# A change to a kernel

A Trainium2 kernel in raw Bass for eight cores. Each change is traced through the code before it is run; then its result is given, and at the end why.

## The inputs

From the reference program:

~~~python
kernel_name = 'mk_prb_d1_jaxref_2048_968005'
def setup_inputs(seed: int = 0):
    np.random.seed(seed)
    _w = jnp.asarray
    def _L0_attn_setup():
        import jax, jax.numpy as jnp
        import numpy as np
        HIDDEN = 2048
        INTER = 4096
        KCONV = 4096
        DT_RANK = 128
        SSM_N = 16
        B_SZ, SEQ = (2, 4096)
        key = jax.random.key(seed)
        ks = jax.random.split(key, 8)
        s = 0.02
        return {'hidden_states': jax.random.normal(ks[0], (B_SZ, SEQ, HIDDEN), jnp.float32), 'W_in': jax.random.normal(ks[1], (2 * INTER, HIDDEN), jnp.float32) * s, 'conv_w': jax.random.normal(ks[2], (INTER, KCONV), jnp.float32) * s, 'W_x': jax.random.normal(ks[3], (DT_RANK + 2 * SSM_N, INTER), jnp.float32) * s, 'W_dt': jax.random.normal(ks[4], (INTER, DT_RANK), jnp.float32) * s, 'b_dt': jax.random.normal(ks[5], (INTER,), jnp.float32) * s, 'D': jnp.ones((INTER,), jnp.float32), 'W_out': jax.random.normal(ks[6], (HIDDEN, INTER), jnp.float32) * s}
    _L0_attn_in = _L0_attn_setup()
    def _L0_ffn_setup():
        import jax, jax.numpy as jnp
        import numpy as np
        B, P = (32, 256)
        DIMS = [2048, 4096, 4096, 2048]
        key = jax.random.key(seed)
        ks = jax.random.split(key, 7)
        def lin(k, fan_out, fan_in):
            s = 1.0 / np.sqrt(fan_in)
            return jax.random.uniform(k, (fan_out, fan_in), jnp.float32, -s, s)
        return {'classifier_input': jax.random.normal(ks[0], (B, P, DIMS[0]), jnp.float32), 'W1': lin(ks[1], DIMS[1], DIMS[0]), 'b1': jax.random.uniform(ks[2], (DIMS[1],), jnp.float32, -0.02, 0.02), 'W2': lin(ks[3], DIMS[2], DIMS[1]), 'b2': jax.random.uniform(ks[4], (DIMS[2],), jnp.float32, -0.02, 0.02), 'W3': lin(ks[5], DIMS[3], DIMS[2]), 'b3': jax.random.uniform(ks[6], (DIMS[3],), jnp.float32, -0.02, 0.02)}
    _L0_ffn_in = _L0_ffn_setup()
    _d = {
        "L0_attn_hidden_states": _L0_attn_in["hidden_states"],
        "L0_attn_W_in": _L0_attn_in["W_in"],
        "L0_attn_conv_w": _L0_attn_in["conv_w"],
        "L0_attn_W_x": _L0_attn_in["W_x"],
        "L0_attn_W_dt": _L0_attn_in["W_dt"],
        "L0_attn_b_dt": _L0_attn_in["b_dt"],
        "L0_attn_D": _L0_attn_in["D"],
        "L0_attn_W_out": _L0_attn_in["W_out"],
        "L0_ffn_W1": _L0_ffn_in["W1"],
        "L0_ffn_b1": _L0_ffn_in["b1"],
        "L0_ffn_W2": _L0_ffn_in["W2"],
        "L0_ffn_b2": _L0_ffn_in["b2"],
        "L0_ffn_W3": _L0_ffn_in["W3"],
        "L0_ffn_b3": _L0_ffn_in["b3"],
    }
    _x0 = _d["L0_attn_hidden_states"]
    _d["L0_attn_hidden_states"] = jax.random.normal(jax.random.fold_in(jax.random.key(seed), 1), (1, 8192, 2048), dtype=_x0.dtype)
    del _x0
    return _d
~~~

## The kernel

This version passes the check below.

~~~python
import numpy as np
import ml_dtypes
from contextlib import ExitStack
import concourse.bass as bass
import concourse.mybir as mybir
from concourse.bass_utils import run_bass_kernel_spmd
F32 = mybir.dt.float32
F16 = mybir.dt.float16
BF16 = mybir.dt.bfloat16
AF = mybir.ActivationFunctionType
ALU = mybir.AluOpType
HID = 2048
INTER = 4096
SEQ = 8192
N_CORES = 8
TC = SEQ // N_CORES
NT = TC // 128
TH = 512
NPAIR = 16
NCH = 4
CW = 256
NRING = 7
BLK = {"11": 0, "22": 1, "12": 2, "21": 3}
FM = [
    dict(w="WX", nk=8, kind="copy", dst="X1S", src=None),
    dict(w="WZ", nk=8, kind="silu", dst="ZS", src=None),
    dict(w="W1", nk=8, kind="relu", bcol=0, dst="H1S", src=None),
    dict(w="WC", nk=16, kind="gate", dst="GS", src="X1S"),
    dict(w="W2", nk=16, kind="relu", bcol=32, dst="H2S", src="H1S"),
]
TM = [
    dict(w="WO", src="GS"),
    dict(w="W3", src="H2S"),
]
class Ctr:
    def __init__(self, name):
        self.name = name
        self.v = 0
        self.h = None
class Line:
    def __init__(self):
        self.ops = []
        self.met = {}
    def need(self, *toks):
        for t in toks:
            if t is None:
                continue
            c, v = t
            if self.met.get(c, 0) < v:
                self.met[c] = v
                self.ops.append(lambda e, c=c, v=v: e.wait_ge(c.h, v))
    def do(self, fn, c=None, n=1):
        if c is None:
            self.ops.append(fn)
            return None
        c.v += n
        self.ops.append(lambda e: fn(e).then_inc(c.h, n))
        return (c, c.v)
def build_program():
    nc = bass.Bass("TRN2", target_bir_lowering=False)
    dram = {}
    def din(name, shape, dt):
        dram[name] = nc.dram_tensor(name, shape, dt, kind="ExternalInput")
    din("X", [TC, HID], F32)
    for st in FM:
        din(st["w"], [128, NPAIR * 4 * st["nk"] * 128], F16)
    for st in TM:
        din(st["w"], [128, NCH * 4 * 16 * CW], F16)
    din("CONST", [128, 97], F32)
    din("IDH", [128, 128], BF16)
    din("BB3", [128, HID], F32)
    dram["OUT"] = nc.dram_tensor("OUT", [TC, HID], F32, kind="ExternalOutput")
    for name in ("X1S", "ZS", "H1S", "GS", "H2S"):
        dram[name] = nc.dram_tensor(name, [128, 4 * 16 * TH], BF16, kind="Internal")
    sp, pool, pe, dve, act = Line(), Line(), Line(), Line(), Line()
    ctrs = []
    def ctr(name):
        c = Ctr(name)
        ctrs.append(c)
        return c
    c_pe, c_act, c_dve, c_pool = ctr("pe"), ctr("act"), ctr("dve"), ctr("pool")
    c_wr = [ctr(f"wr{i}") for i in range(12)]
    c_wo = [ctr(f"wo{i}") for i in range(9)]
    c_xl = [ctr(f"xl{i}") for i in range(NT)]
    c_k = [ctr(f"k{i}") for i in range(2)]
    c_st = [ctr(f"st{i}") for i in range(3)]
    c_zl = [ctr(f"zl{i}") for i in range(3)]
    c_fl = [ctr(f"fl{i}") for i in range(7)]
    c_hl = [ctr(f"hl{i}") for i in range(4)]
    c_bx = [ctr(f"bx{i}") for i in range(2)]
    c_b3 = ctr("b3")
    c_rs = [ctr(f"rs{i}") for i in range(NRING)]
    with ExitStack() as ctx:
        def sb(name, cols, dt):
            return ctx.enter_context(nc.sbuf_tensor(name, [128, cols], dt))
        sF = sb("sF", 7 * 8192, BF16)
        sW = sb("sW", 9 * 4096, F16)
        sM = sb("sM", 5120, F32)
        sST = sb("sST", NT * 32, F32)
        sCN = sb("sCN", 97, F32)
        sID = sb("sID", 128, BF16)
        ps = [ctx.enter_context(nc.psum_tensor(f"ps{b}", [128, 512], F32)) for b in range(8)]
        for c in ctrs:
            c.h = ctx.enter_context(nc.semaphore(c.name))
        def f_at(slot, dt=BF16, lo=0, n=8192):
            ap = sF[:, slot * 8192 + lo:slot * 8192 + lo + n]
            return ap if dt == BF16 else ap.bitcast(dt)
        def f_f32(slot, half):
            return sF[:, slot * 8192 + half * 4096:slot * 8192 + (half + 1) * 4096].bitcast(F32)
        def e_buf(i):
            return sM[:, i * 512:(i + 1) * 512]
        def fbuf(i):
            return sM[:, 1024 + i * 512:1024 + (i + 1) * 512]
        def stg(i, q=None):
            ap = sM[:, 2048 + i * 1024:2048 + (i + 1) * 1024].bitcast(BF16)
            return ap if q is None else ap[:, q * 512:(q + 1) * 512]
        def ring(i):
            return sM[:, 1024 + i * 512:1024 + (i + 1) * 512]
        def b3_at(half):
            c0 = 1024 + NRING * 512 + half * CW
            return sM[:, c0:c0 + CW].unsqueeze(1).broadcast_to([128, 2, CW])
        def by_tiles(ap):
            return ap.rearrange("p (b i) -> p b i", b=2)
        tk_cn = act.do(lambda e: e.dma_start(sCN[:], dram["CONST"][:]), c_k[0], 16)
        tk_id = act.do(lambda e: e.dma_start(sID[:], dram["IDH"][:]), c_k[1], 16)
        def xt(j):
            if j < 6:
                return f_f32(4 + j // 2, j % 2)
            return sW[:, (j - 2) * 4096:(j - 1) * 4096].bitcast(F32)
        def xtm(j):
            return sM[:, (j % 4) * 1024:(j % 4 + 1) * 1024].bitcast(BF16)
        tk_x = {}
        tk_norm = {}
        def load_x(j):
            tk_x[j] = sp.do(lambda e: e.dma_start(xt(j), dram["X"][j * 128:(j + 1) * 128, :]),
                            c_xl[j], 16)
        pairs = [(si, p) for si in range(len(FM)) for p in range(NPAIR)]
        NG = len(pairs)
        gran = [None] * 18
        tk_wr = {}
        raw_at = {}
        def raw_base(g):
            nk = FM[pairs[g][0]]["nk"]
            return (g % 6) * 4096 if nk == 8 else ((g - 48) % 3) * 8192
        holder = [None] * 12
        next_w = [0]
        def load_ready(upto, ahead):
            while next_w[0] < min(NG, upto + 1 + ahead):
                g = next_w[0]
                n4 = 4 * FM[pairs[g][0]]["nk"] * 128
                places = range(raw_base(g) // 2048, (raw_base(g) + n4) // 2048)
                if any(holder[x] is not None and holder[x] > upto for x in places):
                    return
                load_w(g)
                for x in places:
                    holder[x] = g
                next_w[0] += 1
        def load_w(g):
            si, p = pairs[g]
            st = FM[si]
            nk = st["nk"]
            n = nk * 128
            base = raw_base(g)
            raw_at[g] = base
            g0, gn = base // 2048, 4 * n // 2048
            ci = 2 * (base // 4096)
            toks = [None, None]
            for a in ((1, 0) if g == 0 else (0, 1)):
                sp.need(*[gran[x] for x in range(g0 + a * gn // 2, g0 + (a + 1) * gn // 2)])
                c0 = (p * 4 + 2 * a) * n
                toks[a] = sp.do(
                    lambda e, a=a, c0=c0, base=base, n=n, w=st["w"]:
                    e.dma_start(sW[:, base + 2 * a * n:base + (2 * a + 2) * n],
                                dram[w][:, c0:c0 + 2 * n]),
                    c_wr[ci + a], 16)
            tk_wr[g] = toks
        def w_at(g, m):
            n = FM[pairs[g][0]]["nk"] * 128
            if m in (3, 7, 6, 4):
                c0 = raw_at[g] + {3: 0, 7: 1, 6: 2, 4: 3}[m] * n
            else:
                c0 = 24576 + (g % 2) * 6144 + {5: 0, 2: 1, 1: 2}[m] * 2048
            return c0, n
        tk_w = {}
        def w_op(line, c, out, a, b, sub):
            return line.do(lambda e: e.tensor_tensor(out, a, b, ALU.subtract if sub else ALU.add), c)
        def w_sum(g, m):
            c0, n = w_at(g, m)
            raw = [sW[:, raw_at[g] + i * n:raw_at[g] + (i + 1) * n] for i in range(4)]
            out = sW[:, c0:c0 + n]
            a, b, sub = {5: (0, 1, False), 2: (2, 3, False), 1: (0, 3, False),
                         6: (2, 0, True), 7: (1, 3, True)}[m]
            dve.need(tk_wr[g][0] if m == 5 else None, tk_wr[g][1] if m != 5 else None)
            if m in (5, 2, 1):
                dve.need(gran[c0 // 2048])
            else:
                dve.need(tk_w[(g, {6: 2, 7: 5}[m])], tk_w[(g, 1)])
            tk_w[(g, m)] = w_op(dve, c_dve, out, raw[a], raw[b], sub)
        form = {}
        form_tok = {}
        rawblk = {}
        def f_sum(si, m, out, a, b, sub, dt, nchunk, n, toks):
            got = []
            w = n // nchunk
            for i in range(nchunk):
                dve.need(*toks)
                o, x, y = (v[:, i * w:(i + 1) * w] for v in (out, a, b))
                got.append(w_op(dve, c_dve, o, x, y, sub))
            form[(si, m)] = out
            form_tok[(si, m)] = got
        tk_pe = {}
        def product(key, si, m, bank, g, extra):
            st = FM[si]
            nk = st["nk"]
            c0, _ = w_at(g, m)
            rhs = form[(si, m)]
            ftok = form_tok[(si, m)]
            per = nk // len(ftok)
            if m in (3, 4):
                pe.need(tk_wr[g][0 if m == 3 else 1])
            else:
                pe.need(tk_w[(g, m)])
            pe.need(*extra)
            first = m in (5, 2, 1)
            for k in range(nk):
                if k % per == 0:
                    pe.need(ftok[k // per])
                last = k == nk - 1
                def mm(e, k=k, st0=(first and k == 0), last=last):
                    return e.matmul(ps[bank][:], sW[:, c0 + k * 128:c0 + (k + 1) * 128],
                                    rhs[:, k * TH:(k + 1) * TH], start=st0, stop=last,
                                    skip_group_check=True)
                tk = pe.do(mm, c_pe if last else None)
            tk_pe[key] = tk
        for j in range(NT):
            load_x(j)
        load_ready(-1, 4)
        tk_rstd, tk_evac, bank_tok = {}, {}, {}
        EVB = [4, 5, 6, 7]
        evac_of = {}
        ev_n = [0]
        def stats_dve(j):
            sbase = j * 32
            dve.need(tk_x[j])
            for q in range(4):
                t = dve.do(lambda e, q=q: e.bn_stats(sST[:, sbase + q * 6:sbase + q * 6 + 6],
                                                     xt(j)[:, q * 512:(q + 1) * 512]), c_dve)
            dve.need(t)
            return dve.do(lambda e: e.bn_aggr(sST[:, sbase + 24:sbase + 26],
                                              sST[:, sbase:sbase + 24]), c_dve)
        def rstd_act(j, tok):
            sbase = j * 32
            act.need(tok, tk_cn)
            t = act.do(lambda e: e.activation(sST[:, sbase + 26:sbase + 27], sST[:, sbase + 25:sbase + 26],
                                              AF.Ln, bias=sCN[:, 96:97], scale=1.0), c_act)
            act.need(t)
            tk_rstd[j] = act.do(lambda e: e.activation(sST[:, sbase + 27:sbase + 28],
                                                       sST[:, sbase + 26:sbase + 27],
                                                       AF.Exp, bias=0.0, scale=-0.5), c_act)
        def norm(j, line, c):
            sbase = j * 32
            line.need(tk_rstd[j], tk_x[j])
            if j >= 4:
                line.need(tk_tr[j - 4])
            tk_norm[j] = line.do(lambda e: e.tensor_scalar(
                xtm(j), xt(j), sST[:, sbase + 24:sbase + 25], sST[:, sbase + 27:sbase + 28],
                ALU.subtract, ALU.mult), c)
        def negmean_dve(j):
            sbase = j * 32
            dve.need(tok_a[j])
            tk_neg[j] = dve.do(lambda e: e.tensor_scalar(
                sST[:, sbase + 29:sbase + 30], sST[:, sbase + 24:sbase + 25], -1.0, None, ALU.mult), c_dve)
        def nmr_act(j):
            sbase = j * 32
            act.need(tk_rstd[j], tk_neg[j])
            tk_nmr[j] = act.do(lambda e: e.activation(
                sST[:, sbase + 28:sbase + 29], sST[:, sbase + 29:sbase + 30], AF.Copy, bias=0.0,
                scale=sST[:, sbase + 27:sbase + 28]), c_act)
        def norm_act(j):
            sbase = j * 32
            act.need(tk_nmr[j], tk_x[j])
            if j >= 4:
                act.need(tk_tr[j - 4])
            tk_norm[j] = act.do(lambda e: e.activation(
                xtm(j), xt(j), AF.Identity, bias=sST[:, sbase + 28:sbase + 29],
                scale=sST[:, sbase + 27:sbase + 28]), c_act)
        tok_a = {}
        tk_nmr = {}
        tk_neg = {}
        tk_tr = {}
        tr_tok = {}
        def transposes(j):
            pe.need(tk_norm[j], tk_id)
            for q in ((0, 1) if j < 4 else (1, 0)):
                b = EVB[ev_n[0] % 4]
                pe.need(bank_tok.get(b))
                view = ps[b][:].bitcast(BF16)
                for kk in range(8):
                    k = q * 8 + kk
                    tok = pe.do(lambda e, k=k, kk=kk, view=view: e.transpose(
                        view[:, kk * 128:(kk + 1) * 128],
                        xtm(j)[:, k * 128:(k + 1) * 128], sID[:]), c_pe if kk == 7 else None)
                tr_tok[(j, q)] = (b, tok)
                ev_n[0] += 1
            tk_tr[j] = tok
        XN = {"22": (0, 0), "11": (0, 4096), "12": (2, 0), "21": (2, 4096)}
        def evac_tr(j, q, line):
            b, tok = tr_tok[(j, q)]
            blk = f"{q + 1}{j // 4 + 1}"
            s, lo = XN[blk]
            dst = f_at(s, F16, lo, 4096).rearrange("p (k t) -> p k t", k=8)[:, :, (j % 4) * 128:(j % 4 + 1) * 128]
            src = ps[b][:].bitcast(BF16).rearrange("p (k t) -> p k t", k=8)
            if line is dve:
                dve.need(tok)
                t = dve.do(lambda e: e.tensor_copy(dst, src), c_dve)
            else:
                act.need(tok)
                t = act.do(lambda e: e.activation(dst, src, AF.Copy, bias=0.0, scale=1.0), c_act)
            bank_tok[b] = evac_of[(j, q)] = t
            tk_evac.setdefault(blk, []).append(t)
        xn = {b: f_at(s, F16, lo, 4096) for b, (s, lo) in XN.items()}
        OUT1, OUT3, OUT4 = f_at(3, F16, 0, 4096), f_at(1, F16, 0, 4096), f_at(1, F16, 4096, 4096)
        def by_tile(ap, t):
            return ap.rearrange("p (k t) -> p k t", k=8)[:, :, t * 128:(t + 1) * 128]
        def tile_form(m, t):
            out, a, b, sub = {1: (OUT1, "11", "22", False), 3: (OUT3, "12", "22", True)}[m]
            dve.need(evac_of[(t, 0)] if m == 1 else evac_of[(t + 4, 0)], evac_of[(t + 4, 1)])
            tok = w_op(dve, c_dve, by_tile(out, t), by_tile(xn[a], t), by_tile(xn[b], t), sub)
            form[(0, m)], form_tok[(0, m)] = out, [tok]
        def S(j):
            tok_a[j] = stats_dve(j)
        def N(j):
            norm(j, dve, c_dve)
        def N_act(j):
            nmr_act(j)
            norm_act(j)
        def R(j):
            rstd_act(j, tok_a[j])
        def E(j, q, line=act):
            evac_tr(j, q, line)
        S(0)
        R(0)
        S(1)
        R(1)
        N(0)
        transposes(0)
        S(2)
        negmean_dve(2)
        N(1)
        transposes(1)
        E(0, 0)
        E(0, 1)
        R(2)
        N_act(2)
        transposes(2)
        S(3)
        R(3)
        E(1, 0)
        E(1, 1)
        S(4)
        negmean_dve(4)
        N(3)
        transposes(3)
        R(4)
        N_act(4)
        S(5)
        E(2, 0)
        E(2, 1)
        transposes(4)
        R(5)
        E(3, 0)
        E(3, 1)
        S(6)
        N(5)
        transposes(5)
        R(6)
        E(4, 1)
        E(4, 0)
        S(7)
        N(6)
        E(5, 1)
        R(7)
        E(5, 0, dve)
        transposes(6)
        w_sum(0, 2)
        for si in range(3):
            form[(si, 2)], form_tok[(si, 2)] = xn["11"], [tk_evac["11"][-1]]
        product((0, 2), 0, 2, 1, 0, [])
        N(7)
        transposes(7)
        E(6, 1)
        E(7, 1)
        gran[8] = gran[9] = tk_norm[6]
        gran[10] = gran[11] = tk_norm[7]
        load_ready(-1, 5)
        w_sum(0, 5)
        w_sum(1, 2)
        E(6, 0, dve)
        w_sum(1, 5)
        for si in range(3):
            form[(si, 5)], form_tok[(si, 5)] = xn["22"], [tk_evac["22"][-1]]
        E(7, 0, dve)
        for t in range(4):
            tile_form(1, t)
        w_sum(0, 1)
        product((0, 5), 0, 5, 0, 0, [])
        product((1, 2), 0, 2, 4, 1, [bank_tok[4]])
        product((1, 5), 0, 5, 3, 1, [])
        for t in range(4):
            tile_form(3, t)
        def early_forms():
            f_sum(0, 4, OUT4, xn["21"], xn["11"], True, F16, 2, 4096, [tk_evac["21"][-1], tk_evac["11"][-1]])
        def late_forms():
            f_sum(0, 6, xn["12"], xn["12"], xn["11"], False, F16, 2, 4096,
                  [form_tok[(0, 3)][-1], tk_evac["12"][-1]])
            f_sum(0, 7, xn["21"], xn["21"], xn["22"], False, F16, 2, 4096, [form_tok[(0, 4)][-1]])
            for si in (1, 2):
                for m in (1, 3, 4, 6, 7):
                    form[(si, m)], form_tok[(si, m)] = form[(0, m)], form_tok[(0, m)]
        tk_xc = {}
        def x_copy(j):
            rows = slice(j * 128, (j + 1) * 128)
            tk_xc[j] = act.do(lambda e: e.dma_start(dram["OUT"][rows, :], dram["X"][rows, :]), c_bx[j % 2], 16)
        tk_s2, tk_d, tk_e, tk_c22, tk_c11 = {}, {}, {}, {}, {}
        tk_o = {}
        tk_store = {}
        tk_z = {}
        stored = {}
        bank_a, bank_b, bank_c = {}, {}, {}
        def banks(g):
            s = g % 2
            return 3 * s, 3 * s + 1, 3 * s + 2
        def snap_b(g):
            _, b, _ = banks(g)
            act.need(tk_pe[(g, 2)], tk_c11.get(g - 2), tk_o.get((g - 2, "11")), tk_c22.get(g - 2))
            tk_s2[g] = act.do(lambda e: e.activation(e_buf(g % 2), ps[b][:], AF.Copy, bias=0.0, scale=1.0), c_act)
        def make_d(g):
            a, _, _ = banks(g)
            dve.need(tk_s2[g], tk_pe[(g, 5)])
            tk_d[g] = dve.do(lambda e: e.tensor_tensor(e_buf(g % 2), ps[a][:], e_buf(g % 2), ALU.add), c_dve)
        def make_e(g):
            _, _, c = banks(g)
            dve.need(tk_d[g], tk_pe[(g, 1)])
            tk_e[g] = dve.do(lambda e: e.tensor_tensor(e_buf(g % 2), ps[c][:], e_buf(g % 2), ALU.subtract), c_dve)
        def bias_of(st, p, half):
            col = st["bcol"] + half * 16 + p
            return sCN[:, col:col + 1]
        def d_of(p, half):
            return sCN[:, 64 + half * 16 + p:65 + half * 16 + p]
        def free_stage(line, g):
            line.need(tk_store.get(g - 3))
        def emit_final(g, blk, src, tok):
            si, p = pairs[g]
            st = FM[si]
            half = int(blk[0]) - 1
            dst = stg(g % 3, BLK[blk])
            kind = st["kind"]
            if kind == "gate":
                dve.need(tok, tk_z[g])
                tk_o[(g, blk)] = dve.do(lambda e: e.scalar_tensor_tensor(
                    dst, src, d_of(p, half), dst, ALU.mult, ALU.mult), c_dve)
                return
            act.need(tok)
            free_stage(act, g)
            if kind == "copy":
                fn = lambda e: e.activation(dst, src, AF.Copy, bias=0.0, scale=1.0)
            elif kind == "silu":
                fn = lambda e: e.activation(dst, src, AF.Silu, bias=0.0, scale=1.0)
            else:
                fn = lambda e: e.activation(dst, src, AF.Relu, bias=bias_of(st, p, half), scale=1.0)
            tk_o[(g, blk)] = act.do(fn, c_act)
        def close(g, m):
            a, b, _ = banks(g)
            si, p = pairs[g]
            direct = FM[si]["kind"] == "copy"
            blk = "22" if m == 6 else "11"
            bank = a if m == 6 else b
            dve.need(tk_pe[(g, m)], tk_e[g])
            if direct:
                free_stage(dve, g)
                out = stg(g % 3, BLK[blk])
            elif m == 6:
                dve.need(tk_o.get((g - 2, "22")))
                out = fbuf(g % 2)
            else:
                out = e_buf(g % 2)
            t = dve.do(lambda e: e.tensor_tensor(out, ps[bank][:], e_buf(g % 2), ALU.add), c_dve)
            (tk_c22 if m == 6 else tk_c11)[g] = t
            if direct:
                tk_o[(g, blk)] = t
            else:
                emit_final(g, blk, out, t)
        def store_pair(g):
            si, p = pairs[g]
            d = dram[FM[si]["dst"]][:, :].rearrange("p (b k t) -> p b k t", b=4, k=16)[:, :, p, :]
            pool.need(*[tk_o[(g, b)] for b in BLK])
            tk_store[g] = pool.do(
                lambda e: e.dma_start(d, stg(g % 3).rearrange("p (b t) -> p b t", b=4)), c_st[g % 3], 16)
            stored[FM[si]["dst"]] = [tk_store[x] for x in range(max(0, g - 2), g + 1)]
        def load_z(g):
            si, p = pairs[g]
            s = dram["ZS"][:, :].rearrange("p (b k t) -> p b k t", b=4, k=16)[:, :, p, :]
            pool.need(tk_store.get(g - 3), *stored["ZS"])
            tk_z[g] = pool.do(
                lambda e: e.dma_start(stg(g % 3).rearrange("p (b t) -> p b t", b=4), s), c_zl[g % 3], 16)
        SLOT = {3: {5: 4, 2: 5, 1: 0, 6: 6, 7: 3, 3: 1, 4: 2}}
        def follow(cur):
            return {5: cur[5], 2: cur[2], 1: cur[1], 6: cur[3], 7: cur[4], 3: cur[6], 4: cur[7]}
        for s in (4, 5, 6):
            SLOT[s] = follow(SLOT[s - 1])
        SRC = {3: "X1S", 4: "H1S", 5: "GS", 6: "H2S"}
        LAND = {"22": 5, "11": 2, "12": 6, "21": 7}
        tk_raw = {}
        def load_blk(s, blk, toks, q=pool):
            slot = SLOT[s][LAND[blk]]
            c = c_fl[slot] if q is pool else c_hl[BLK[blk]]
            q.need(*toks)
            q.need(*stored[SRC[s]])
            o = BLK[blk] * 8192
            tk_raw[(s, blk)] = q.do(lambda e: e.dma_start(f_at(slot), dram[SRC[s]][:, o:o + 8192]),
                                       c, 16)
        def new_forms(s, m, toks=()):
            def at(x):
                return f_at(SLOT[s][LAND[x]])
            if m in (5, 2):
                blk = {5: "22", 2: "11"}[m]
                form[(s, m)], form_tok[(s, m)] = at(blk), [tk_raw[(s, blk)]]
                return
            a, b, sub = {1: ("11", "22", False), 3: ("12", "22", True), 4: ("21", "11", True),
                         6: ("12", "11", False), 7: ("21", "22", False)}[m]
            need = [tk_raw[(s, a)], tk_raw[(s, b)], *toks]
            if m == 6:
                need.append(form_tok[(s, 3)][-1])
            if m == 7:
                need.append(form_tok[(s, 4)][-1])
            f_sum(s, m, f_at(SLOT[s][m]), at(a), at(b), sub, BF16, 4, 8192, need)
        def phase_a(g, between=None):
            si, _ = pairs[g]
            a, b, c = banks(g)
            if g > 1:
                product((g, 5), si, 5, a, g, [tk_c22.get(g - 2)])
                product((g, 2), si, 2, b, g, [tk_c11.get(g - 2), tk_s2.get(g - 2)])
            if between is not None:
                phase_c(between)
            product((g, 1), si, 1, c, g, [tk_e.get(g - 2)])
            n = FM[si]["nk"] * 128
            for m in (5, 2, 1):
                gran[w_at(g, m)[0] // 2048] = tk_pe[(g, m)]
        def phase_b(g):
            si, _ = pairs[g]
            a, b, _ = banks(g)
            product((g, 3), si, 3, a, g, [tk_d[g]])
            product((g, 4), si, 4, b, g, [tk_s2[g]])
        def phase_c(g):
            si, _ = pairs[g]
            a, b, _ = banks(g)
            product((g, 6), si, 6, a, g, [tk_o[(g, "12")]])
            product((g, 7), si, 7, b, g, [tk_o[(g, "21")]])
            n4 = 4 * FM[si]["nk"] * 128
            for x in range(raw_at[g] // 2048, (raw_at[g] + n4) // 2048):
                gran[x] = tk_pe[(g, 7)]
        def is_last(g):
            return g + 1 == NG or pairs[g + 1][0] != pairs[g][0]
        out_first = {}
        for g in range(NG):
            si, p = pairs[g]
            st = FM[si]
            kind = st["kind"]
            s_next = si + 1
            first = p == 0 and si >= 3
            if first:
                phase_a(g, between=g - 1)
                snap_b(g)
                if si == 3:
                    new_forms(si, 3, [tk_pe[(g - 1, 4)]])
                w_sum(g + 1, 5)
                w_sum(g + 1, 2)
                make_d(g)
                close(g - 1, 6)
                if si != 3:
                    new_forms(si, 3, [tk_pe[(g - 1, 6)]])
                close(g - 1, 7)
                new_forms(si, 4, [tk_pe[(g - 1, 7)]])
                make_e(g)
                w_sum(g + 1, 1)
                w_sum(g, 6)
                w_sum(g, 7)
                new_forms(si, 6)
            else:
                if g == 1:
                    pe.need(*[bank_tok[x] for x in EVB])
                phase_a(g)
                if g > 0:
                    phase_c(g - 1)
                snap_b(g)
                if 0 < g < NG - 1:
                    w_sum(g + 1, 5)
                    w_sum(g + 1, 2)
                make_d(g)
                if g == 0:
                    early_forms()
                if g + 1 < NG:
                    w_sum(g + 1, 1)
                make_e(g)
                w_sum(g, 6)
                w_sum(g, 7)
                if g == 0:
                    late_forms()
                if g > 0:
                    close(g - 1, 6)
                    close(g - 1, 7)
            phase_b(g)
            a, b, _ = banks(g)
            emit_final(g, "12", ps[a][:], tk_pe[(g, 3)])
            emit_final(g, "21", ps[b][:], tk_pe[(g, 4)])
            if first:
                new_forms(si, 7)
            load_ready(g - 1, 6)
            last = is_last(g)
            tail = last and si >= 2
            if tail and si >= 3:
                load_blk(s_next, "22", [tk_pe[(g, 5)]])
                load_blk(s_next, "11", [tk_pe[(g, 2)]])
            if tail and si == 2:
                load_blk(s_next, "21", [tk_pe[(g, 1)]])
            if g > 0:
                store_pair(g - 1)
            if tail and si >= 3:
                load_blk(s_next, "12", [tk_pe[(g, 3)]])
                load_blk(s_next, "21", [tk_pe[(g, 4)]])
            if si == 2 and p == 8:
                bg = [tk_norm[j] for j in range(6)]
                load_blk(3, "22", bg)
                load_blk(3, "11", bg)
                load_blk(3, "12", bg)
            if si == 4 and p % 2 == 0 and p < 16:
                x_copy(p // 2)
            if g + 1 < NG and FM[pairs[g + 1][0]]["kind"] == "gate":
                load_z(g + 1)
            if tail:
                new_forms(s_next, 5)
                new_forms(s_next, 2)
                if g + 1 < NG:
                    new_forms(s_next, 1, [tk_pe[(g, 1)]] if si >= 3 else [tk_pe[(g, 5)], tk_pe[(g, 2)]])
        L = NG - 1
        def slot_toks(i):
            return [gran[2 * i], gran[2 * i + 1]]
        base_of = {g: raw_at[g] // 4096 for g in (L - 2, L - 1, L)}
        order = [base_of[L - 2], base_of[L - 2] + 1, base_of[L - 1], base_of[L - 1] + 1, 6, 7, 8]
        late = [base_of[L], base_of[L] + 1]
        wslot = {}
        wtok = {}
        wfree = {}
        def o_at(i):
            return sW[:, i * 4096:(i + 1) * 4096]
        def o_load(si, c, key, slot):
            a, b = int(key[0]) - 1, int(key[1]) - 1
            c0 = ((c * 2 + a) * 2 + b) * 4096
            sp.need(*wfree[slot])
            wslot[(si, c, key)] = slot
            wtok[(si, c, key)] = sp.do(
                lambda e: e.dma_start(o_at(slot), dram[TM[si]["w"]][:, c0:c0 + 4096]), c_wo[slot], 16)
        def o_sum(si, c, m, slot=None):
            x, y, sub = {5: ("11", "12", False), 2: ("21", "22", False), 1: ("11", "22", False),
                         6: ("21", "11", True), 7: ("12", "22", True)}[m]
            ax, ay = o_at(wslot[(si, c, x)]), o_at(wslot[(si, c, y)])
            toks = [wtok[(si, c, x)], wtok[(si, c, y)]]
            if slot is None:
                slot = wslot[(si, c, x)]
                toks += [wtok[(si, c, {6: 2, 7: 5}[m])][-1], wtok[(si, c, 1)][-1]]
            else:
                toks += wfree[slot]
            out = o_at(slot)
            wslot[(si, c, m)] = slot
            got = []
            for i in range(2):
                dve.need(*toks)
                got.append(w_op(dve, c_dve, out[:, i * 2048:(i + 1) * 2048], ax[:, i * 2048:(i + 1) * 2048],
                                ay[:, i * 2048:(i + 1) * 2048], sub))
            wtok[(si, c, m)] = got
        a_l, b_l, c_l = banks(L)
        a_k, b_k, c_k = banks(L - 1)
        OB = {"A": [6, 7], "B": [a_k, b_k], "C": [c_k, c_l]}
        ob_tok = {6: [], 7: [], a_k: [tk_c22[L - 1]], b_k: [tk_c11[L - 1]], c_k: [tk_e[L - 1]], c_l: [tk_e[L]]}
        e_start = []
        def o_product(si, c, m, extra):
            s = 5 + si
            bs = OB[{5: "A", 3: "A", 6: "A", 2: "B", 4: "B", 7: "B", 1: "C"}[m]]
            key = {3: "11", 4: "22"}.get(m, m)
            w = o_at(wslot[(si, c, key)])
            wt = wtok[(si, c, key)]
            wts = wt if isinstance(wt, list) else [wt]
            lhs = form[(s, m)]
            ftok = form_tok[(s, m)]
            per = 16 // len(ftok)
            wper = 16 // len(wts)
            for u in range(2):
                pe.need(*extra(u))
                for tp in (2 * u, 2 * u + 1):
                    lo = (tp % 2) * CW
                    for k in range(16):
                        if tp == 0 and k % per == 0:
                            pe.need(ftok[k // per])
                        if tp == 0 and k % wper == 0:
                            pe.need(wts[k // wper])
                        last = k == 15
                        start = m in (5, 2, 1) and k == 0 and tp % 2 == 0
                        def mm(e, tp=tp, k=k, start=start, last=last, bank=bs[u], lo=lo):
                            return e.matmul(ps[bank][:, lo:lo + CW],
                                            lhs[:, k * TH + tp * 128:k * TH + (tp + 1) * 128],
                                            w[:, k * CW:(k + 1) * CW], start=start, stop=last,
                                            skip_group_check=True)
                        t = pe.do(mm, c_pe if last and tp % 2 == 1 else None)
                tk_pe[("o", si, c, m, u)] = t
            wfree[wslot[(si, c, key)]] = [t]
        ot = {}
        items = [(si, c, m, u) for si in range(2) for c in range(NCH) for m in (3, 4, 6, 7) for u in range(2)]
        tk_ro, tk_rst = {}, {}
        def place(name, si, c, m, u):
            ih, th = {3: (0, 1), 4: (1, 0), 6: (1, 1), 7: (0, 0)}[m]
            r0 = th * 512 + u * 256
            c0 = ih * 1024 + c * CW
            return dram[name][r0:r0 + 256, c0:c0 + CW].rearrange("(b p) i -> p b i", b=2)
        def r_store(n):
            si, c, m, u = items[n]
            i = n % NRING
            pool.need(tk_ro[n], tk_rst.get(n - 32))
            if n == 0:
                pool.need(tk_xc[6], tk_xc[7])
            dst = place("OUT", si, c, m, u)
            tk_rst[n] = pool.do(lambda e: e.dma_start(dst, ring(i).rearrange("p (b i) -> p b i", b=2),
                                                      accum_op=ALU.add), c_rs[i], 16)
        def o_snap(si, c, u):
            act.need(tk_pe[("o", si, c, 2, u)], ot.get(("c11", u)))
            if (si, c) == (0, 0):
                act.need(*e_start)
            ot[("s2", u)] = act.do(lambda e: e.activation(e_buf(u), ps[OB["B"][u]][:], AF.Copy,
                                                          bias=0.0, scale=1.0), c_act)
        def o_d(si, c, u):
            dve.need(ot[("s2", u)], tk_pe[("o", si, c, 5, u)])
            ot[("d", u)] = dve.do(lambda e: e.tensor_tensor(e_buf(u), ps[OB["A"][u]][:], e_buf(u), ALU.add), c_dve)
        def o_e(si, c, u):
            dve.need(ot[("d", u)], tk_pe[("o", si, c, 1, u)])
            ot[("e", u)] = dve.do(lambda e: e.tensor_tensor(e_buf(u), ps[OB["C"][u]][:], e_buf(u),
                                                            ALU.subtract), c_dve)
        def ring_free(line, n):
            if n < NRING:
                line.need(*e_start, *[tk_store[x] for x in (L, L - 1, L - 2)])
            else:
                line.need(tk_rst[n - NRING])
        b3_used = []
        tk_b3 = {}
        def b3_load(c):
            sp.need(*(b3_used[-1:] or [*e_start, *[tk_store[x] for x in (L, L - 1, L - 2)]]))
            c0 = 1024 + NRING * 512
            src = dram["BB3"][:, :].rearrange("p (h n i) -> p h n i", h=2, n=NCH)[:, :, c, :]
            tk_b3[c] = sp.do(lambda e: e.dma_start(sM[:, c0:c0 + 2 * CW].rearrange("p (h i) -> p h i", h=2), src),
                             c_b3, 16)
        def o_close(n):
            si, c, m, u = items[n]
            r = ring(n % NRING)
            bank = ps[OB["A" if m in (3, 6) else "B"][u]][:]
            tok = tk_pe[("o", si, c, m, u)]
            half = {3: 0, 4: 1, 6: 1, 7: 0}[m]
            if m in (3, 4) and si == 0:
                act.need(tok)
                ring_free(act, n)
                tk_ro[n] = act.do(lambda e: e.activation(r, bank, AF.Copy, bias=0.0, scale=1.0), c_act)
                return
            if m in (3, 4):
                dve.need(tok, tk_b3[c])
                ring_free(dve, n)
                tk_ro[n] = dve.do(lambda e: e.tensor_tensor(by_tiles(r), by_tiles(bank), b3_at(half), ALU.add), c_dve)
                return
            base, bt = e_buf(u), ot[("e", u)]
            if si == 1:
                if m == 6:
                    ring_free(dve, n)
                base = r if m == 6 else e_buf(u)
                dve.need(ot[("e", u)], tk_b3[c], ot.get(("c22", u)) if m == 7 else None)
                bt = dve.do(lambda e: e.tensor_tensor(by_tiles(base), by_tiles(e_buf(u)), b3_at(half), ALU.add), c_dve)
                b3_used.append(bt)
            dve.need(tok, bt)
            ring_free(dve, n)
            tk_ro[n] = dve.do(lambda e: e.tensor_tensor(r, bank, base, ALU.add), c_dve)
            ot[({6: "c22", 7: "c11"}[m], u)] = tk_ro[n]
        for i in range(9):
            wfree[i] = [t for t in slot_toks(i) if t is not None]
        def o_prepare(si, c, slots, then=lambda key: None):
            for key, s in zip(("11", "12", "21", "22"), slots[:4]):
                o_load(si, c, key, s)
                then(key)
            return slots[4:7]
        chunks = [(si, c) for si in range(2) for c in range(NCH)]
        sum_slots = {}
        def refresh(slots):
            for s in slots:
                wfree[s] = [t for t in slot_toks(s) if t is not None]
        refresh(order)
        sum_slots[0] = o_prepare(0, 0, order)
        o_sum(0, 0, 5, sum_slots[0][0])
        new_forms(5, 1, [tk_pe[(L, 1)]])
        o_sum(0, 0, 2, sum_slots[0][1])
        o_sum(0, 0, 1, sum_slots[0][2])
        def finish_pairs():
            phase_c(L)
            close(L, 6)
            new_forms(5, 3, [tk_pe[(L, 6)]])
            close(L, 7)
            store_pair(L)
            refresh(late)
            e_start.extend(t for g in (L - 1, L) for t in (tk_c22[g], tk_c11[g], tk_o[(g, "22")], tk_o[(g, "11")]))
        def phase_oa(x):
            si, c = chunks[x]
            def free_of(which, key):
                return lambda u: ob_tok[OB[which][u]] if x == 0 else [ot[(key, u)]]
            o_product(si, c, 5, free_of("A", "c22"))
            o_product(si, c, 2, free_of("B", "c11"))
            if x == 0:
                finish_pairs()
            o_product(si, c, 1, free_of("C", "e"))
        def close_items(x, which):
            for i in which:
                o_close(8 * x + i)
                r_store(8 * x + i)
        for x, (si, c) in enumerate(chunks):
            s = 5 + si
            n0 = 8 * x
            phase_oa(x)
            if si == 1:
                b3_load(c)
            for u in range(2):
                o_snap(si, c, u)
                o_d(si, c, u)
            if x == 0:
                new_forms(5, 4, [tk_pe[(L, 7)]])
            for u in range(2):
                o_e(si, c, u)
            if c == 0:
                new_forms(s, 6)
            o_sum(si, c, 6)
            o_product(si, c, 3, lambda u: [ot[("d", u)]])
            o_product(si, c, 4, lambda u: [ot[("s2", u)]])
            nxt = x + 1 < len(chunks)
            switch = c == NCH - 1 and si == 0
            if nxt:
                mine = [wslot[(si, c, k)] for k in (5, 2, 1, "11", "22")]
                if x == 0:
                    spare = late
                slots = spare + mine
                after = {}
                if switch:
                    after = {"12": ("22", 5), "21": ("11", 2)}
                sum_slots[x + 1] = o_prepare(*chunks[x + 1], slots, lambda key: [
                    load_blk(6, blk, [tk_pe[("o", si, c, m, 1)]], sp) for blk, m in [after[key]]] if key in after else None)
                if switch:
                    load_blk(6, "12", [tk_pe[("o", si, c, 3, 1)]], sp)
                    load_blk(6, "21", [tk_pe[("o", si, c, 4, 1)]], sp)
            if c == 0:
                close_items(x, (0, 1))
                o_sum(si, c, 7)
                new_forms(s, 7)
                close_items(x, (2, 3))
            else:
                o_sum(si, c, 7)
                close_items(x, (0, 1, 2, 3))
            if switch:
                new_forms(6, 5)
                new_forms(6, 2)
                new_forms(6, 1, [tk_pe[("o", si, c, 1, 1)]])
            if nxt:
                o_sum(*chunks[x + 1], 5, sum_slots[x + 1][0])
            o_product(si, c, 6, lambda u: [tk_ro[n0 + u]])
            o_product(si, c, 7, lambda u: [tk_ro[n0 + 2 + u]])
            spare = [wslot[(si, c, 6)], wslot[(si, c, 7)]]
            close_items(x, (4, 5))
            if nxt:
                o_sum(*chunks[x + 1], 2, sum_slots[x + 1][1])
            close_items(x, (6, 7))
            if switch:
                new_forms(6, 3, [tk_pe[("o", si, c, 6, 1)]])
            if nxt:
                o_sum(*chunks[x + 1], 1, sum_slots[x + 1][2])
            if switch:
                new_forms(6, 4, [tk_pe[("o", si, c, 7, 1)]])
        for n in range(len(items) - NRING, len(items)):
            pool.need(tk_rst[n])
        block = ctx.enter_context(nc.Block())
        @block.sync
        def _(e):
            for fn in sp.ops:
                fn(e)
        @block.gpsimd
        def _(e):
            for fn in pool.ops:
                fn(e)
        @block.tensor
        def _(e):
            for fn in pe.ops:
                fn(e)
        @block.vector
        def _(e):
            for fn in dve.ops:
                fn(e)
        @block.scalar
        def _(e):
            for fn in act.ops:
                fn(e)
    return nc
def _stage_pairs(W, nk):
    return np.ascontiguousarray(
        W.reshape(2, 16, 128, 2, nk, 128).transpose(5, 1, 0, 3, 4, 2).reshape(128, 16 * 4 * nk * 128)
    ).astype(np.float16)
def _stage_chunks(W):
    return np.ascontiguousarray(
        W.reshape(2, NCH, CW, 2, 16, 128).transpose(5, 1, 0, 3, 4, 2).reshape(128, NCH * 4 * 16 * CW)
    ).astype(np.float16)
def kernel(**inputs):
    X = np.asarray(inputs["L0_attn_hidden_states"], np.float32).reshape(SEQ, HID)
    W_in = np.asarray(inputs["L0_attn_W_in"], np.float32)
    conv_w = np.asarray(inputs["L0_attn_conv_w"], np.float32)
    W_out = np.asarray(inputs["L0_attn_W_out"], np.float32)
    D = np.asarray(inputs["L0_attn_D"], np.float32)
    W1 = np.asarray(inputs["L0_ffn_W1"], np.float32)
    b1 = np.asarray(inputs["L0_ffn_b1"], np.float32)
    W2 = np.asarray(inputs["L0_ffn_W2"], np.float32)
    b2 = np.asarray(inputs["L0_ffn_b2"], np.float32)
    W3 = np.asarray(inputs["L0_ffn_W3"], np.float32)
    b3 = np.asarray(inputs["L0_ffn_b3"], np.float32)
    _unused = (inputs["L0_attn_W_x"], inputs["L0_attn_W_dt"],
               inputs["L0_attn_b_dt"])
    del _unused
    consts = np.zeros((128, 97), np.float32)
    consts[:, 96] = 1e-5
    consts[:, 0:32] = b1.reshape(32, 128).T
    consts[:, 32:64] = b2.reshape(32, 128).T
    consts[:, 64:96] = D.reshape(32, 128).T
    shared = {
        "WX": _stage_pairs(W_in[:INTER], 8), "WZ": _stage_pairs(W_in[INTER:], 8),
        "W1": _stage_pairs(W1, 8), "WC": _stage_pairs(conv_w, 16), "W2": _stage_pairs(W2, 16),
        "WO": _stage_chunks(W_out), "W3": _stage_chunks(W3),
        "CONST": consts, "IDH": np.eye(128, dtype=np.float32).astype(ml_dtypes.bfloat16),
        "BB3": np.ascontiguousarray(np.broadcast_to(b3, (128, HID))),
    }
    nc = build_program()
    in_maps = []
    for c in range(N_CORES):
        in_maps.append({"X": np.ascontiguousarray(X[c * TC:(c + 1) * TC]), **shared})
    res = run_bass_kernel_spmd(nc, in_maps, core_ids=list(range(N_CORES)))
    out = np.concatenate([np.asarray(r["OUT"]) for r in res.results], axis=0)
    return out.reshape(1, SEQ, HID).astype(np.float32)
~~~

## The check

Each version is built for the chip and then run in the instruction-level simulator with its race detector on. The run must end, and the outputs must be finite and agree with the reference within bounds. A version can fail by a data race, a semaphore race, a deadlock, NaN or inf, wrong values, a read of memory that it has not written, or a refusal by the build. The simulator fills memory that was never written with NaN and refuses most reads of bytes that still belong to an earlier tile. The race detector takes semaphore waits and drains, with what follows from them, as order. Queue order serves between TensorE's matmuls and transposes, except in the row-tile case below; on another engine it does not order a compute instruction's write after an earlier compute instruction's read, whatever the distance. It also counts as data races, when nothing orders them, two engines on one PSUM bank and 32-partition quadrant, reads included; two matmuls from different row tiles of one tiling mode into one bank and quadrant; and two Pool instructions in which different Q7 cores both read or both write the same 16 partitions, the cores being counted from each operand's start partition. A wait on an engine's compute instruction covers its earlier compute instructions. Most reads of SBUF or PSUM bytes last written under another tensor's name are refused, padding included.

## Change 1, to the kernel above

~~~diff
--- before.py
+++ after.py
@@ -89,6 +89,8 @@
     c_hl = [ctr(f"hl{i}") for i in range(4)]
     c_bx = [ctr(f"bx{i}") for i in range(2)]
     c_b3 = ctr("b3")
+    c_res = [ctr(f"res{i}") for i in range(2)]
+    c_end = [ctr(f"end{i}") for i in range(2)]
     c_rs = [ctr(f"rs{i}") for i in range(NRING)]
     with ExitStack() as ctx:
         def sb(name, cols, dt):
@@ -265,6 +267,15 @@
             tk_norm[j] = line.do(lambda e: e.tensor_scalar(
                 xtm(j), xt(j), sST[:, sbase + 24:sbase + 25], sST[:, sbase + 27:sbase + 28],
                 ALU.subtract, ALU.mult), c)
+        def norm_halves(j):
+            sbase = j * 32
+            for q in (1, 0):
+                dve.need(tk_rstd[j], tk_x[j], tk_tr[j - 4])
+                tk_norm[j] = dve.do(lambda e, q=q: e.tensor_scalar(
+                    xtm(j)[:, q * 1024:(q + 1) * 1024], xt(j)[:, q * 1024:(q + 1) * 1024],
+                    sST[:, sbase + 24:sbase + 25], sST[:, sbase + 27:sbase + 28],
+                    ALU.subtract, ALU.mult), c_dve)
+                tk_half[(j, q)] = tk_norm[j]
         def negmean_dve(j):
             sbase = j * 32
             dve.need(tok_a[j])
@@ -287,11 +298,13 @@
         tok_a = {}
         tk_nmr = {}
         tk_neg = {}
+        tk_half = {}
         tk_tr = {}
         tr_tok = {}
         def transposes(j):
-            pe.need(tk_norm[j], tk_id)
+            pe.need(tk_id)
             for q in ((0, 1) if j < 4 else (1, 0)):
+                pe.need(tk_half.get((j, q), tk_norm[j]))
                 b = EVB[ev_n[0] % 4]
                 pe.need(bank_tok.get(b))
                 view = ps[b][:].bitcast(BF16)
@@ -371,22 +384,20 @@
         E(3, 0)
         E(3, 1)
         S(6)
+        negmean_dve(6)
         N(5)
         transposes(5)
         R(6)
+        N_act(6)
+        S(7)
+        transposes(6)
         E(4, 1)
+        R(7)
         E(4, 0)
-        S(7)
-        N(6)
         E(5, 1)
-        R(7)
+        w_sum(0, 2)
         E(5, 0, dve)
-        transposes(6)
-        w_sum(0, 2)
-        for si in range(3):
-            form[(si, 2)], form_tok[(si, 2)] = xn["11"], [tk_evac["11"][-1]]
-        product((0, 2), 0, 2, 1, 0, [])
-        N(7)
+        norm_halves(7)
         transposes(7)
         E(6, 1)
         E(7, 1)
@@ -394,15 +405,17 @@
         gran[10] = gran[11] = tk_norm[7]
         load_ready(-1, 5)
         w_sum(0, 5)
+        E(6, 0, dve)
+        for si in range(3):
+            form[(si, 2)], form_tok[(si, 2)] = xn["11"], [tk_evac["11"][-1]]
+            form[(si, 5)], form_tok[(si, 5)] = xn["22"], [tk_evac["22"][-1]]
         w_sum(1, 2)
-        E(6, 0, dve)
         w_sum(1, 5)
-        for si in range(3):
-            form[(si, 5)], form_tok[(si, 5)] = xn["22"], [tk_evac["22"][-1]]
         E(7, 0, dve)
         for t in range(4):
             tile_form(1, t)
         w_sum(0, 1)
+        product((0, 2), 0, 2, 1, 0, [])
         product((0, 5), 0, 5, 0, 0, [])
         product((1, 2), 0, 2, 4, 1, [bank_tok[4]])
         product((1, 5), 0, 5, 3, 1, [])
@@ -721,9 +734,22 @@
             r0 = th * 512 + u * 256
             c0 = ih * 1024 + c * CW
             return dram[name][r0:r0 + 256, c0:c0 + CW].rearrange("(b p) i -> p b i", b=2)
+        def is_end(n):
+            return n >= len(items) - 2
+        tk_res = {}
+        def res_load(n):
+            si, c, m, u = items[n]
+            sp.need(tk_rst[n - 32], tk_rst[n - NRING])
+            src = place("OUT", si, c, m, u)
+            tk_res[n] = sp.do(lambda e: e.dma_start(by_tiles(ring(n % NRING)), src), c_res[u], 16)
         def r_store(n):
             si, c, m, u = items[n]
             i = n % NRING
+            if is_end(n):
+                sp.need(tk_ro[n])
+                dst = place("OUT", si, c, m, u)
+                tk_rst[n] = sp.do(lambda e: e.dma_start(dst, by_tiles(ring(i))), c_end[u], 16)
+                return
             pool.need(tk_ro[n], tk_rst.get(n - 32))
             if n == 0:
                 pool.need(tk_xc[6], tk_xc[7])
@@ -780,6 +806,10 @@
                 dve.need(ot[("e", u)], tk_b3[c], ot.get(("c22", u)) if m == 7 else None)
                 bt = dve.do(lambda e: e.tensor_tensor(by_tiles(base), by_tiles(e_buf(u)), b3_at(half), ALU.add), c_dve)
                 b3_used.append(bt)
+                if is_end(n):
+                    dve.need(bt, tk_res[n])
+                    bt = dve.do(lambda e: e.tensor_tensor(r, r, e_buf(u), ALU.add), c_dve)
+                    base = r
             dve.need(tok, bt)
             ring_free(dve, n)
             tk_ro[n] = dve.do(lambda e: e.tensor_tensor(r, bank, base, ALU.add), c_dve)
@@ -821,6 +851,8 @@
             o_product(si, c, 1, free_of("C", "e"))
         def close_items(x, which):
             for i in which:
+                if is_end(8 * x + i):
+                    res_load(8 * x + i)
                 o_close(8 * x + i)
                 r_store(8 * x + i)
         for x, (si, c) in enumerate(chunks):
@@ -884,7 +916,7 @@
             if switch:
                 new_forms(6, 4, [tk_pe[("o", si, c, 7, 1)]])
         for n in range(len(items) - NRING, len(items)):
-            pool.need(tk_rst[n])
+            (sp if is_end(n) else pool).need(tk_rst[n])
         block = ctx.enter_context(nc.Block())
         @block.sync
         def _(e):
~~~

### Trace

1. The hunks in order.
   - Two counter lists, `c_res` and `c_end`, of two semaphores each.
   - `norm_halves(j)`: two DVE `tensor_scalar` ops over 1024-column halves of `xtm(j)`, with tokens in `tk_half`.
   - `transposes(j)`: the wait on the norm moves inside the `q` loop.
   - The prologue schedule: tile 6 is normalised on ACT (`negmean_dve(6)`, `N_act(6)`); `S(7)` and `transposes(6)` move up; `R(7)`, `w_sum(0, 2)`, `E(6, 0, dve)` and the first product move. This touches PSUM banks 4 to 7 and 1, `xtm(2)`, `xtm(3)` and `sST`.
   - `is_end`, `res_load`, and an SP path in `r_store` for the last two items: ring slots, OUT in DRAM, `c_res`, `c_end`.
   - `o_close` adds the reloaded OUT block into the ring; `close_items` issues the loads; the final waits are split between SP and Pool.

2. Counters. Each of the four new semaphores gets a single increment of 16, by one DMA for one `u`. No two DMAs share one, so no wait on them can be met by a mixture.

3. `norm_halves(7)`. The destination is `xtm(3)`, sM columns 3072 to 4095 as 2048 BF16, last read by `transposes(3)`. Both halves need `tk_rstd[7]`, `tk_x[7]` and `tk_tr[3]`. The scalars are sST columns 248 and 251: mean from `bn_aggr` (DVE, before the ACT chain that yields `tk_rstd[7]`) and rstd. `S(7)` and `R(7)` both precede it in the text. Half `q=1` is 1024..2047, exactly the k = 8..15 that `transposes` reads for `q=1`. The source is SBUF fp32 and the scalars are [128,1] fp32, legal on VectorE. `tk_norm[7]` ends as the later half's token, so the `gran[10]`, `gran[11]` release covers both reads of `xt(7)`. Closed.

4. `N_act(6)`. `nmr_act(6)` needs `tk_rstd[6]` (made by `R(6)` just before) and `tk_neg[6]` (made by `negmean_dve(6)`, which waits on `tok_a[6]`). `norm_act(6)` needs `tk_nmr[6]`, `tk_x[6]`, and `tk_tr[2]` for `xtm(2)`. Every operand is written before its read. `gran[8] = gran[9] = tk_norm[6]` is now an ACT token; the DVE statistics reads of `xt(6)` are behind it through `tok_a[6]` and `tk_rstd[6]`.

5. The bank rotation under the new order. `b = EVB[ev_n[0] % 4]`, two steps per tile:
   - j=0: banks 4, 5; j=1: 6, 7; j=2: (2,0) in 4, (2,1) in 5; j=3: 6, 7.
   - j=4 starts at `ev_n` = 8 with q order (1, 0): (4,1) in bank 4, (4,0) in bank 5.
   - j=5: (5,1) in 6, (5,0) in 7.
   - j=6 starts at `ev_n` = 12: (6,1) in bank 4, (6,0) in bank 5.
   - j=7: 6 and 7.
   The protection against overwriting is `pe.need(bank_tok.get(b))`, evaluated when Python calls `transposes`; `bank_tok[b]` is set only by `evac_tr`.

6. Which token does each call see?
   - `transposes(4)` comes after `E(2, 0)` and `E(2, 1)`: it sees their tokens for banks 4 and 5.
   - `transposes(5)` comes after `E(3, 0)` and `E(3, 1)`: right for 6 and 7.
   - `transposes(6)` now stands before `E(4, 1)` and `E(4, 0)`. For bank 4 `bank_tok` still holds the token of `E(2, 0)`, and for bank 5 that of `E(2, 1)`. PE has already met both in `transposes(4)`, so `Line.need` emits nothing.
   - `transposes(7)` comes after `E(5, 1)` and `E(5, 0, dve)`: right.

7. Could another wait order `transposes(6)` after the reads of tile 4? Its remaining waits are `tk_id` and `tk_norm[6]`. `tk_norm[6]` is the ACT count reached by `norm_act(6)`. On the ACT line the sequence is `R(6)`, `nmr_act(6)`, `norm_act(6)`, then `E(4, 1)`, `R(7)`, `E(4, 0)`. Both evacuations have higher `c_act` values than the one awaited. `transposes(5)`, earlier on PE, waits on `tk_norm[5]` (DVE) and the tile-3 evacuations, all before `E(4, 1)` too. Nothing covers it.

8. And in the other direction, does `E(4, 1)` hold PE back? It does `act.need(tok)` with the token of `transposes(4)`'s (4,1) group only, a lower bound PE passed long before. Once `norm_act(6)` completes, PE may write bank 4 on all 128 partitions with the (6,1) transposes, and ACT is free at the same moment to read bank 4 for `E(4, 1)`. The same pair exists on bank 5 with (6,0) and `E(4, 0)`. The Trainium skill's PSUM page says that a TensorE write and a ScalarE read on one bank and quadrant at once raise a collision, with no arbitration by the hardware. Beyond the bank conflict, tile 4's transposed data can be lost before it is copied, giving wrong values in `xn["22"]` and `xn["12"]`.

9. The moved product. `(0, 2)` goes into bank 1, which the transposes never use; its rhs `xn["11"]` waits on `E(3, 0)`, the last of that block. `xn["22"]` takes `tk_evac["22"][-1]`, from `E(7, 1)`, issued earlier in the text. These are sound.

10. The ending. There are 64 items, so the end items are 62 and 63 (m=7, c=3). `res_load(62)` waits for `tk_rst[30]`, the accumulate into the same OUT block, and `tk_rst[55]`, the last user of slot 6; 63 waits for 31 and 56, slot 0. DVE then waits for `bt` and `tk_res[n]`, adds in the ring, waits again, adds the bank and SP stores after `tk_ro[n]`. SP holds no later work that those waits depend on. `by_tiles` gives 2 by 256 columns, matching `place`. No cycle and no gap.

11. Weighing. The tail and the split norm hold up. The prologue puts `transposes(6)` ahead of the evacuations whose tokens it needs, so banks 4 and 5 have a PE write and ACT reads with no order between them. The missing edge exists on every schedule, and a race detector should report it before any comparison of values. Forecast: a data race on PSUM bank 4.

Verdict before the run: it fails with a data race (chance of passing: 3 in 100).

### Result

The version failed with a data race.

~~~text
PsumBankConflict: PSUM bank conflict (core 0): PE WRITE(ps4) and the earlier Activation READ(ps4) both use PSUM bank 4, partitions 0-31, and nothing orders them: the earlier instruction is Activation instruction #31 and engine PE is only synchronized with Activation instructions through #30.
Prior Instruction I-13839 : ACT Activation out=[dt.float16@sF_set:[[57344, 128], [512, 8], [1, 128]]] in=[dt.bfloat16@ps4_set:[[1024, 128], [1, 1024]], 0, 1, 0] func=ActivationFunctionType.Copy  update:S[act]++1
Current Instruction I-916 :  PE Matmult out=[dt.bfloat16@ps4_set:[[1024, 128], [1, 128]]] in=[dt.bfloat16@sID_set:[[128, 128], [1, 128]], dt.bfloat16@sM_set+5120:[[10240, 128], [1, 128]]] start_tensor_calc=True stop_tensor_calc=True is_transpose=True tile_size=(128, 128) tile_position=(0, 0) 
~~~

## Trying a fix

Steps 6 to 8 found this fault. The prior read, into `sF` at offset 0, is `E(4, 1)`; the current matmul, reading `sM` at 5120, is the first (6,1) transpose in bank 4. Both evacuations must precede `transposes(6)` in the text, so their tokens are registered.

~~~diff
--- before.py
+++ after.py
@@ -391,8 +391,8 @@
         N_act(6)
         S(7)
-        transposes(6)
         E(4, 1)
         R(7)
         E(4, 0)
+        transposes(6)
         E(5, 1)
         w_sum(0, 2)
~~~

`bank_tok` now holds the tile 4 evacuations of banks 4 and 5 when `transposes(6)` asks, so PE waits for both reads. `E(4, 0)` follows `R(7)` on ACT, which needs `S(7)` on DVE; none of these needs `transposes(6)`, so no cycle arises. `transposes(7)` already follows the tile 5 evacuations. The unexercised ending could hide a second fault, but its loads, adds and stores are linked by waits. Passing is very probable. Chance of passing: 92 in 100.

The patched version failed with a data race.

~~~text
RaceCondition: Single-core race (core 0)
WRITE(sM) without proper synchronization with prior op WRITE(sM) that updates res0 to 16, but this WRITE only waited on res0 >= 0. The prior op is SDMA packets on HWDGE queue of SP (qSPDynamicHW) engines 0,1,2,3,4,5,6,7,8,9,10,11,12,13,14,15 (#208 on engine 0).
Prior Instruction I-378 :  SP DMACopy out=[dt.float32@sM_set+4096:[[5120, 128], [256, 2], [1, 256]]] in=[dt.float32@OUT_set+768:[[2048, 128], [262144, 2], [1, 256]]] queue=qSPDynamicHW mode=Copy oob_is_err=True cce_op=AluOpType.bypass single_packet=False ant_dge_precooked=True  update:S[res0]+=16
Current Instruction I-13757 : DVE TensorTensor out=[dt.float32@sM_set+4096:[[5120, 128], [1, 512]]] in=[dt.float32@sM_set:[[5120, 128], [1, 512]], dt.float32@sM_set+4608:[[5120, 128], [0, 2], [1, 256]]] op=AluOpType.add  update:S[dve]++1
~~~

### A second try, on top of the first

The bank conflict is gone; this is a second fault that it hid. `res_load(62)` writes `ring(6)`, column 1024 + 6 * 512 = 4096, and raises `res0`. The DVE instruction writes that slot from `e_buf(0)` and the bias at 4608, though for m = 7 `base` was `e_buf(u)`. `Line.do` stores the lambda and runs it only after the trace; by then the change's `base = r` has rebound its free variable. The bias add therefore writes the ring before the wait on `tk_res[n]`, overwriting the reloaded block and leaving `e_buf` without the bias. Item 63 has the same slip, which the trace missed. The first lambda must bind `base` at creation; this keeps `base = r` for the last add and mends both items.

~~~diff
--- before.py
+++ after.py
@@ -805,5 +805,5 @@
                 base = r if m == 6 else e_buf(u)
                 dve.need(ot[("e", u)], tk_b3[c], ot.get(("c22", u)) if m == 7 else None)
-                bt = dve.do(lambda e: e.tensor_tensor(by_tiles(base), by_tiles(e_buf(u)), b3_at(half), ALU.add), c_dve)
+                bt = dve.do(lambda e, base=base: e.tensor_tensor(by_tiles(base), by_tiles(e_buf(u)), b3_at(half), ALU.add), c_dve)
                 b3_used.append(bt)
                 if is_end(n):
~~~

The bias add of items 62 and 63 now stays in `e_buf(u)`. The ring add follows with waits on `bt` and `tk_res[n]`, and the bank add follows that. For m = 6 `base` is `r` throughout, so nothing changes there. The other new lambdas read names that are not rebound, or bind `q`. The SP stores wait for `tk_ro[n]`, and the OUT blocks are ordered through `tk_rst[30]` and `tk_rst[31]`. What remains is the unverified comparison of values. Chance of passing: 93 in 100.

The patched version passed the check.

The last run passes, so both orders now hold in the simulator; the patched version was not run on a chip. The patch cures both faults. `transposes(6)` keeps its place ahead of `transposes(7)` on PE and gives up only the unsafe early start. The first try's "linked by waits" was false: the bias add had no wait on the load. The second try's "overwriting the reloaded block" is one outcome; the load may also land last.

## Why change 1 failed

The Trainium skill's PSUM page gives the rule: a TensorE write and a ScalarE read on one bank and quadrant must be ordered. Before the change, `transposes(6)` stood after `E(4, 1)` and `E(4, 0)`, so the guard returned tile 4's tokens. A chip could be harmed too: if the two accesses overlap, a collision is raised without arbitration, and tile 4's data can be overwritten before it is copied.

The second fault has its own rule: a deferred lambda reads a free variable when it runs, not when it is made. Before the change nothing reassigned `base` after the bias add was recorded, so late binding did no harm.

The trace in hindsight. The forecast of a data race on bank 4 was right. Steps 6 and 7 decided it.

Step 10 is false: "No cycle and no gap." For items 62 and 63 the bias add went into the ring slot with no order against `res_load`, as the run of the first try shows for item 62. If the load lands last, the bias is lost; if the add lands last, the reloaded block is lost.

Step 11 is false for the same reason: "The tail and the split norm hold up". The tail did not.

No message names the bank 5 pair or item 63, but the code shows the same slip there, and the same lines mend it.

To carry over. When a call that looks up a reuse token at trace time is moved, check that the call which records the last reader's token still comes first. When a new line reassigns a local after a deferred lambda was made, check whether the lambda binds it early.
